# A change to a kernel

A Trainium2 kernel in Tile for eight cores. Each change is traced through the code before it is run; then its result is given, and at the end why.

## The inputs

From the reference program:

~~~python
kernel_name = 'mk_xattn_seq_d1_seqx_r4_c0a098'
~~~

The reference program's inputs, by name, type and shape, before any split over the cores:

~~~text
x: bfloat16 [2, 1024, 256]
ctx_768: bfloat16 [2, 154, 192]
L0_xattn_ln1_g: bfloat16 [256]
L0_xattn_ln1_b: bfloat16 [256]
L0_xattn_ln2_g: bfloat16 [256]
L0_xattn_ln2_b: bfloat16 [256]
L0_xattn_ln3_g: bfloat16 [256]
L0_xattn_ln3_b: bfloat16 [256]
L0_xattn_sa_wq: bfloat16 [256, 1024]
L0_xattn_sa_wk: bfloat16 [256, 1024]
L0_xattn_sa_wv: bfloat16 [256, 1024]
L0_xattn_sa_wo: bfloat16 [1024, 256]
L0_xattn_sa_bo: bfloat16 [256]
L0_xattn_ca_wq: bfloat16 [256, 1024]
L0_xattn_ca_wk: bfloat16 [192, 1024]
L0_xattn_ca_wv: bfloat16 [192, 1024]
L0_xattn_ca_wo: bfloat16 [1024, 256]
L0_xattn_ca_bo: bfloat16 [256]
L0_xattn_ff_w1: bfloat16 [256, 2048]
L0_xattn_ff_b1: bfloat16 [2048]
L0_xattn_ff_w2: bfloat16 [1024, 256]
L0_xattn_ff_b2: bfloat16 [256]
~~~

## The kernel

This version passes the check below.

~~~python
import contextlib
import functools
import concourse.bass as bass
from concourse import masks, mybir
from concourse.kernels.custom_comms.operand import DstId, remote_transfer
from concourse.libnrt import (
    TRN2_NUM_CORES_PER_NODE,
    PhysicalAddress,
    get_dma_mask_from_physical,
    logical_to_physical_core_id,
)
BF = mybir.dt.bfloat16
F32 = mybir.dt.float32
ACT = mybir.ActivationFunctionType
ALU = mybir.AluOpType
NODE = TRN2_NUM_CORES_PER_NODE
CHIP = [list(range(8))]
EPS = 1e-5
NH = 16
VW = 65
KW = 512
CW = KW + 2 * 4 * VW
XK = 2 * 154
XW = XK + 2 * 4 * VW
def input_shard_spec():
    return {
        "x": ("core_a", ("core_b", "hbm"), None),
        "ctx_768": ("core_a", None, None),
        "L0_xattn_ca_wk": (None, ("core_b", "hbm")),
        "L0_xattn_ca_wv": (None, ("core_b", "hbm")),
    }
@functools.cache
def phys_table(node):
    return tuple(logical_to_physical_core_id(lg, node, trn_type="TRN2") for lg in range(NODE))
@functools.cache
def routes(node, lg, targets):
    ps = phys_table(node)
    per = min(16, min(bin(get_dma_mask_from_physical(ps[lg], ps[t])).count("1") for t in targets)) // len(targets)
    taken, out = 0, []
    for t in targets:
        free = get_dma_mask_from_physical(ps[lg], ps[t]) & ~taken
        mine = [e for e in range(16) if free >> e & 1][:per]
        assert len(mine) == per
        m = sum(1 << e for e in mine)
        taken |= m
        out.append((t, m))
    return tuple(out)
def arms_n():
    return NODE if phys_table(0) == phys_table(1) else 4 * NODE
def send_to(node, lg, targets, src, dst_of):
    ps = phys_table(node)
    res = []
    for t, m in routes(node, lg, targets):
        pa = PhysicalAddress.from_phys(ps[t])
        dst, sem = dst_of(t)
        res.append(
            remote_transfer(
                dst_ids=[DstId(rid=pa.rid, pnc=pa.pnc)], dma_engine_mask=m, remote_sem=sem, src=src, dst=dst
            )
        )
    return res
def kernel(tc, ins, outs):
    nc = tc.nc
    I = {k.replace("L0_xattn_", ""): v for k, v in ins.items()}
    out = outs[0]
    SYNC = mybir.DependencyInfo(mybir.DependencyClass.Sync, mybir.DependencyReason.DATA)
    ENG = mybir.EngineType
    with (
        tc.sbuf_pool(name="const", bufs=1) as cp,
        tc.sbuf_pool(name="work", bufs=3) as wp,
        tc.psum_pool(name="psc", bufs=2) as pss,
        tc.psum_pool(name="psa", bufs=2) as psa,
        tc.psum_pool(name="psm", bufs=2) as psm,
        contextlib.ExitStack() as stack,
    ):
        x_sb = cp.tile([128, 2, 256], BF, name="x_sb")
        nc.sync.dma_start(out=x_sb[:], in_=I["x"].rearrange("o (t p) d -> p (o t) d", p=128))
        vec1 = cp.tile([4, 128], BF, name="vec1")
        for i, n in enumerate(("ln1_g", "ln1_b")):
            nc.scalar.dma_start(out=vec1[2 * i : 2 * i + 2, :], in_=I[n].rearrange("(a b) -> a b", b=128))
        wqkv = cp.tile([128, 3, 2, 1024], BF, name="wqkv")
        WQ = ("sa_wk", "sa_wq", "sa_wv")
        for lo, hi in ((0, 256), (256, 1024)):
            for j, n in enumerate(WQ):
                nc.sync.dma_start(out=wqkv[:, j, :, lo:hi], in_=I[n].rearrange("(k p) n -> p k n", p=128)[:, :, lo:hi])
        ctx_sb = cp.tile([77, 2, 192], BF, name="ctx_sb")
        cwk = cp.tile([96, 2, 256], BF, name="cwk")
        cwv = cp.tile([96, 2, 256], BF, name="cwv")
        nc.sync.dma_start(out=ctx_sb[:], in_=I["ctx_768"].rearrange("o (t p) d -> p (o t) d", p=77))
        nc.sync.dma_start(out=cwk[:], in_=I["ca_wk"].rearrange("(k p) n -> p k n", p=96))
        nc.sync.dma_start(out=cwv[:], in_=I["ca_wv"].rearrange("(k p) n -> p k n", p=96))
        vec2 = cp.tile([24, 128], BF, name="vec2")
        bo = cp.tile([128, 3, 256], BF, name="bo")
        wo = cp.tile([128, 8, 256], BF, name="wo")
        cwq = cp.tile([128, 2, 1024], BF, name="cwq")
        cwo = cp.tile([128, 8, 256], BF, name="cwo")
        w1 = cp.tile([128, 2, 2048], BF, name="w1")
        w2 = cp.tile([128, 8, 256], BF, name="w2")
        def late_loads(after):
            dmas = []
            for i, n in enumerate(("ln2_g", "ln2_b", "ln3_g", "ln3_b")):
                dmas.append((vec2[2 * i : 2 * i + 2, :], I[n].rearrange("(a b) -> a b", b=128)))
            dmas.append((vec2[8:24, :], I["ff_b1"].rearrange("(a b) -> a b", b=128)))
            for j, n in enumerate(("sa_bo", "ca_bo", "ff_b2")):
                dmas.append((bo[:, j], I[n][:].unsqueeze(0).to_broadcast([128, 256])))
            dmas += [
                (wo[:], I["sa_wo"].rearrange("(k p) n -> p k n", p=128)),
                (cwq[:], I["ca_wq"].rearrange("(k p) n -> p k n", p=128)),
                (cwo[:], I["ca_wo"].rearrange("(k p) n -> p k n", p=128)),
                (w1[:], I["ff_w1"].rearrange("(k p) n -> p k n", p=128)),
                (w2[:], I["ff_w2"].rearrange("(k p) n -> p k n", p=128)),
            ]
            for o, i in dmas:
                d = nc.sync.dma_start(out=o, in_=i)
                tc.add_manual_dep(d.ins, after.ins.name, SYNC, reason="after the exchange starts")
        warm = cp.tile([128, 512], BF, name="warm")
        nc.vector.memset(warm[:], 0.0)
        ident = cp.tile([128, 128], BF, name="ident")
        masks.make_identity(nc, ident[:])
        neghalf = cp.tile([128, 2], F32, name="neghalf")
        nc.gpsimd.memset(neghalf[:], -0.5)
        nc.scalar.preload_act_table(ACT.Exp)
        def ps1(shape, dt=F32):
            return psm.tile(shape, dt, tag="m", name="m")
        def heat(ap, n):
            for _ in range(n):
                nc.tensor.matmul(ap, lhsT=warm[:, 0:128], rhs=warm[:], start=True, stop=True, skip_group_check=True)
        def pacc():
            return psa.tile([128, 512], F32, tag="acc", name="acc")
        def psc():
            return pss.tile([128, 2, 512], F32, tag="sc", name="sc")
        vec1T = cp.tile([128, 4], F32, name="vec1T")
        vec2T = cp.tile([128, 24], F32, name="vec2T")
        def ln_stats(src, name):
            st = wp.tile([128, 6], F32, tag="st", name="st")
            nc.vector.bn_stats(out=st[:], in_=src)
            mv = wp.tile([128, 2], F32, tag="mv", name="mv")
            nc.vector.bn_aggr(out=mv[:], in_=st[:])
            ve = wp.tile([128, 1], F32, tag="ve", name="ve")
            nc.vector.tensor_scalar(out=ve[:], in0=mv[:, 1:2], scalar1=EPS, scalar2=None, op0=ALU.add)
            rs = wp.tile([128, 1], F32, tag="rs", name="rs")
            nc.gpsimd.tensor_tensor(out=rs[:], in0=ve[:], in1=neghalf[:, 0:1], op=ALU.pow)
            xh = wp.tile([128, 256], BF, tag="xh", name="xh")
            nc.vector.tensor_scalar(
                out=xh[:], in0=src, scalar1=mv[:, 0:1], scalar2=rs[:], op0=ALU.subtract, op1=ALU.mult
            )
            return xh
        def ln_stats2():
            mv = wp.tile([128, 2, 2], F32, tag="mv2", name="mv2")
            for t in range(2):
                st = wp.tile([128, 6], F32, tag="st", name="st")
                nc.vector.bn_stats(out=st[:], in_=x_sb[:, t])
                nc.vector.bn_aggr(out=mv[:, t], in_=st[:])
            ve = wp.tile([128, 2], F32, tag="ve2", name="ve2")
            nc.vector.tensor_scalar(out=ve[:], in0=mv[:, :, 1], scalar1=EPS, scalar2=None, op0=ALU.add)
            rs = wp.tile([128, 2], F32, tag="rs2", name="rs2")
            nc.gpsimd.tensor_tensor(out=rs[:], in0=ve[:], in1=neghalf[:], op=ALU.pow)
            res = []
            for t in range(2):
                xh = wp.tile([128, 256], BF, tag="xh", name="xh")
                nc.vector.tensor_scalar(out=xh[:], in0=x_sb[:, t], scalar1=mv[:, t, 0:1], scalar2=rs[:, t : t + 1],
                                        op0=ALU.subtract, op1=ALU.mult)
                res.append(xh)
            return res
        def ln_T(xh, g, b, hT, col, act=False):
            if act:
                tps = [ps1([128, 128], BF), psa.tile([128, 128], BF, tag="acc", name="acc")]
            else:
                tp = ps1([128, 2, 128], BF)
                tps = [tp[:, k] for k in range(2)]
            for k in range(2):
                nc.tensor.transpose(tps[k][:], xh[:, k * 128 : k * 128 + 128], ident[:])
            for k in range(2):
                o = hT[:, k, col : col + 128]
                if act and k:
                    nc.scalar.activation(out=o, in_=tps[k][:], func=ACT.Identity, scale=g[:, k : k + 1], bias=b[:, k : k + 1])
                else:
                    nc.vector.tensor_scalar(out=o, in0=tps[k][:], scalar1=g[:, k : k + 1], scalar2=b[:, k : k + 1],
                                            op0=ALU.mult, op1=ALU.add)
        qT = [cp.tile([128, 2, 256], BF, name=f"qT{c}") for c in range(4)]
        kv = [cp.tile([128, CW], BF, name=f"kv{c}") for c in range(4)]
        kvr = [[cp.tile([128, CW], BF, name=f"kvr{c}{i}") for i in range(3)] for c in range(4)]
        gath = [cp.tile([128, 7, 256], BF, name=f"gath{t}") for t in range(2)]
        hT = cp.tile([128, 2, 256], BF, name="hT")
        def kv_views(ap):
            kt = ap[:, 0:KW].rearrange("p (r n) -> p r n", r=2)
            va = ap[:, KW:CW].rearrange("p (t h e) -> p t h e", t=2, h=4)
            return kt, va
        for c in range(4):
            nc.gpsimd.memset(kv_views(kv[c])[1][:, :, :, 64:65], 1.0)
        kxo = cp.tile([128, XW], BF, name="kxo")
        kx = [cp.tile([128, XW], BF, name=f"kx{c}") for c in range(4)]
        def kx_views(ap):
            return (ap[:, 0:XK].rearrange("p (r n) -> p r n", r=2),
                    ap[0:77, XK:XW].rearrange("p (t h e) -> p t h e", t=2, h=4))
        def proj_k(c, j=0, dst=None, eng=None):
            kp = ps1([128, 2, 256]) if j == 0 else pacc()[:].rearrange("p (r n) -> p r n", r=2)
            for r in range(2):
                for k in range(2):
                    lo = c * 256 + r * 128
                    nc.tensor.matmul(kp[:, r], lhsT=wqkv[:, j, k, lo : lo + 128], rhs=hT[:, k],
                                     start=(k == 0), stop=(k == 1))
            if j == 0:
                nc.vector.tensor_copy(out=kv_views(kv[c])[0], in_=kp[:])
            elif c == 0:
                nc.scalar.copy(out=qT[c][:], in_=kp[:])
            else:
                nc.vector.tensor_copy(out=qT[c][:], in_=kp[:])
        def proj_v(c):
            va = kv_views(kv[c])[1]
            vp = ps1([128, 2, 256])
            for t in range(2):
                for k in range(2):
                    nc.tensor.matmul(vp[:, t], lhsT=hT[:, k, t * 128 : t * 128 + 128],
                                     rhs=wqkv[:, 2, k, c * 256 : c * 256 + 256], start=(k == 0), stop=(k == 1))
            src = vp[:].rearrange("p t (h e) -> p t h e", h=4)
            if c == 0:
                return nc.vector.tensor_copy(out=va[:, :, :, 0:64], in_=src)
            return nc.scalar.copy(out=va[:, :, :, 0:64], in_=src)
        ctxT = cp.tile([96, 2, 154], BF, name="ctxT")
        def f_vec2():
            vps = ps1([128, 24], BF)
            nc.tensor.transpose(vps[:], vec2[:], ident[0:24, 0:24])
            nc.vector.tensor_copy(out=vec2T[:], in_=vps[:])
        def f_ctxT():
            cps = ps1([96, 2, 2, 78], BF)
            for k in range(2):
                for t in range(2):
                    nc.tensor.transpose(cps[:, k, t, 0:77], ctx_sb[:, t, k * 96 : k * 96 + 96], ident[0:77, 0:77])
            nc.vector.tensor_copy(out=ctxT[:].rearrange("p k (t n) -> p k t n", t=2), in_=cps[:, :, :, 0:77])
        def f_k2():
            kp = ps1([128, 2, 154])
            for r in range(2):
                for k in range(2):
                    nc.tensor.matmul(kp[:, r], lhsT=cwk[:, k, r * 128 : r * 128 + 128],
                                     rhs=ctxT[:, k], start=(k == 0), stop=(k == 1))
            nc.vector.tensor_copy(out=kx_views(kxo)[0], in_=kp[:])
        def f_v2():
            vp = ps1([77, 2, 256])
            for t in range(2):
                for k in range(2):
                    nc.tensor.matmul(vp[:, t], lhsT=ctxT[:, k, t * 77 : t * 77 + 77], rhs=cwv[:, k],
                                     start=(k == 0), stop=(k == 1))
            nc.vector.tensor_copy(out=kx_views(kxo)[1][:, :, :, 0:64], in_=vp[:].rearrange("p t (h e) -> p t h e", h=4))
        class Chunk:
            def __init__(self, qsel, ksel, vsel, part, oT, c):
                self.q, self.k, self.v, self.part, self.oT, self.c = qsel, ksel, vsel, part, oT, c
                self.acc = None
                self.pts = {}
            def qk(self, u, items):
                n = len(items)
                part = self.part
                sc = psc()
                for s, (r, kt) in enumerate(items):
                    for hh in range(2):
                        lo = hh * 64
                        nc.tensor.matmul(sc[0:part, hh, s * 128 : s * 128 + 128],
                                         lhsT=self.k(r, kt)[lo : lo + 64], rhs=self.q(r)[lo : lo + 64],
                                         start=True, stop=True)
                pt = wp.tile([128, 2, 512], BF, tag="pt", name="pt", bufs=12)
                nc.scalar.activation(out=pt[0:part], in_=sc[0:part], func=ACT.Exp, scale=0.125)
                self.pts[u] = (pt, items)
            def pv(self, u, last=False):
                first = self.acc is None
                if first:
                    self.acc = pacc()
                pt, items = self.pts.pop(u)
                for s, (r, kt) in enumerate(items):
                    for hh in range(2):
                        idx = r * 2 + hh
                        nc.tensor.matmul(self.acc[:, idx * VW : idx * VW + VW],
                                         lhsT=pt[0 : self.part, hh, s * 128 : s * 128 + 128], rhs=self.v(r, kt, hh),
                                         start=first, stop=last and s >= len(items) - 2, skip_group_check=True)
                        first = False
            def norm(self):
                a = self.acc[:, 0 : 4 * VW].rearrange("p (h e) -> p h e", e=VW)
                rr = wp.tile([128, 4], F32, tag="r", name="r")
                nc.vector.reciprocal(out=rr[:], in_=a[:, :, 64])
                self.o = wp.tile([128, 256], BF, tag="o", name="o")
                nc.vector.tensor_tensor(
                    out=self.o[:].rearrange("p (h e) -> p h e", e=64), in0=a[:, :, 0:64],
                    in1=rr[:].unsqueeze(2).to_broadcast([128, 4, 64]), op=ALU.mult,
                )
            def trans(self):
                tp = ps1([128, 2, 128], BF)
                for j in range(2):
                    nc.tensor.transpose(tp[:, j], self.o[:, j * 128 : j * 128 + 128], ident[:])
                nc.vector.tensor_copy(out=self.oT[:, 2 * self.c : 2 * self.c + 2], in_=tp[:])
        def self_chunk(t, c, oT):
            def src(kt):
                return kv_views(kv[c][:] if kt < 2 else kvr[c][kt // 2 - 1][:])
            return Chunk(
                lambda r: qT[c][:, r, t * 128 : t * 128 + 128],
                lambda r, kt: src(kt)[0][:, r, (kt % 2) * 128 : (kt % 2) * 128 + 128],
                lambda r, kt, hh: src(kt)[1][:, kt % 2, r * 2 + hh],
                128, oT, c,
            )
        def cross_chunk(c, q2T, oT):
            return Chunk(
                lambda r: q2T[:, 2 * c + r],
                lambda r, kt: kx_views(kx[c])[0][:, r, kt * 77 : kt * 77 + 77],
                lambda r, kt, hh: kx_views(kx[c])[1][:, kt, 2 * r + hh],
                77, oT, c,
            )
        ops = {}
        def out_proj_a(key, oT, w, n=6):
            ops[key] = ps1([128, 256])
            for j in range(n):
                nc.tensor.matmul(ops[key][:], lhsT=oT[:, j], rhs=w[:, j], start=(j == 0), stop=False)
        def out_proj_b(key, oT, w, res, dst, n=6):
            ps = ops.pop(key)
            for j in range(n, 8):
                nc.tensor.matmul(ps[:], lhsT=oT[:, j], rhs=w[:, j], start=False, stop=(j == 7))
            nc.vector.tensor_tensor(out=dst, in0=ps[:], in1=res, op=ALU.add)
        def T(shape, dt, name):
            return [cp.tile(shape, dt, name=f"{name}{t}") for t in range(2)]
        xb, x1, x1b, x2, x2b = (T([128, 256], F32, n) for n in ("xb", "x1", "x1b", "x2", "x2b"))
        oT, oT2, q2T, fT = (T([128, 8, 128], BF, n) for n in ("oT", "oT2", "q2T", "fT"))
        h2T, h3T = (T([128, 2, 128], BF, n) for n in ("h2T", "h3T"))
        y = T([128, 256], BF, "y")
        ge = [[cp.tile([128, 512], F32, name=f"ge{t}{g}") for g in range(2)] for t in range(2)]
        def p_out1a(t):
            nc.gpsimd.tensor_tensor(out=xb[t][:], in0=x_sb[:, t], in1=bo[:, 0], op=ALU.add)
            out_proj_a((1, t), oT[t], wo)
        def p_out1b(t):
            out_proj_b((1, t), oT[t], wo, xb[t][:], x1[t][:])
        xh2, xh3 = {}, {}
        def p_ln2a(t):
            xh2[t] = ln_stats(x1[t][:], "2")
            nc.gpsimd.tensor_tensor(out=x1b[t][:], in0=x1[t][:], in1=bo[:, 1], op=ALU.add)
        def p_ln2b(t):
            ln_T(xh2[t], vec2T[:, 0:2], vec2T[:, 2:4], h2T[t], 0, act=t == 1)
        qps = {}
        def p_q2h(t, g, n):
            qps[t, g] = ps1([128, 4, 128])
            heat(qps[t, g][:].rearrange("p a b -> p (a b)"), n)
        def p_q2(t, g):
            qp = qps[t, g] if (t, g) in qps else ps1([128, 4, 128])
            for j in range(4):
                for k in range(2):
                    nc.tensor.matmul(qp[:, j], lhsT=cwq[:, k, (4 * g + j) * 128 : (4 * g + j) * 128 + 128],
                                     rhs=h2T[t][:, k], start=(k == 0), stop=(k == 1))
            if t:
                nc.scalar.copy(out=q2T[t][:, 4 * g : 4 * g + 4], in_=qp[:])
            else:
                nc.vector.tensor_copy(out=q2T[t][:, 4 * g : 4 * g + 4], in_=qp[:])
        def p_out2a(t):
            out_proj_a((2, t), oT2[t], cwo)
        def p_out2b(t):
            out_proj_b((2, t), oT2[t], cwo, x1b[t][:], x2[t][:])
        def p_ln3a(t):
            xh3[t] = ln_stats(x2[t][:], "3")
            nc.gpsimd.tensor_tensor(out=x2b[t][:], in0=x2[t][:], in1=bo[:, 2], op=ALU.add)
        def p_ln3b(t):
            ln_T(xh3[t], vec2T[:, 4:6], vec2T[:, 6:8], h3T[t], 0, act=t == 1)
        fps = {}
        def p_gate(t, g):
            ps = pacc()
            for j in range(4):
                m = 4 * g + j
                for k in range(2):
                    nc.tensor.matmul(ps[:, j * 128 : j * 128 + 128], lhsT=w1[:, k, 1024 + m * 128 : 1152 + m * 128],
                                     rhs=h3T[t][:, k], start=(k == 0), stop=(k == 1))
            for j in range(4):
                m = 4 * g + j
                nc.scalar.activation(out=ge[t][g][:, j * 128 : j * 128 + 128], in_=ps[:, j * 128 : j * 128 + 128],
                                     func=ACT.Gelu, bias=vec2T[:, 16 + m : 17 + m])
        def p_a(t, g):
            if t not in fps:
                fps[t] = psc()
            for j in range(4):
                m = 4 * g + j
                ps = fps[t][:, g, j * 128 : j * 128 + 128]
                for k in range(2):
                    nc.tensor.matmul(ps, lhsT=w1[:, k, m * 128 : m * 128 + 128], rhs=h3T[t][:, k],
                                     start=(k == 0), stop=(k == 1))
            for j in range(4):
                m = 4 * g + j
                nc.vector.scalar_tensor_tensor(out=fT[t][:, m], in0=fps[t][:, g, j * 128 : j * 128 + 128],
                                               scalar=vec2T[:, 8 + m : 9 + m], in1=ge[t][g][:, j * 128 : j * 128 + 128],
                                               op0=ALU.add, op1=ALU.mult)
        def p_ff2(t):
            ps = ps1([128, 256])
            for m in range(8):
                nc.tensor.matmul(ps[:], lhsT=fT[t][:, m], rhs=w2[:, m], start=(m == 0), stop=(m == 7))
            nc.vector.tensor_tensor(out=y[t][:], in0=ps[:], in1=x2b[t][:], op=ALU.add)
        LOC = [(r, kt) for kt in range(2) for r in range(2)]
        REM = [[(r, kt) for kt in (2 * i, 2 * i + 1) for r in range(2)] for i in (2, 1, 3)]
        S = {(t, c): self_chunk(t, c, oT[t]) for t in range(2) for c in range(4)}
        X = {(t, c): cross_chunk(c, q2T[t], oT2[t]) for t in range(2) for c in range(4)}
        cc = stack.enter_context(
            tc.collective(replica_groups=CHIP, shared_outs=[k[:] for k in sum(kvr, []) + kx + gath], sems=12)
        )
        CH = [(t, c) for t in range(2) for c in range(4)]
        order = tc.manual_schedule(engines={ENG.PE, ENG.Activation})
        with order:
            wps = psc()
            heat(wps[:, 0], 9)
            vps = ps1([128, 4], BF)
            nc.tensor.transpose(vps[:], vec1[:], ident[0:4, 0:4])
            nc.vector.tensor_copy(out=vec1T[:], in_=vps[:])
            xh = ln_stats2()
            nc.gpsimd.memset(kxo[:], 1.0)
            ln_T(xh[0], vec1T[:, 0:2], vec1T[:, 2:4], hT, 0, act=True)
            ln_T(xh[1], vec1T[:, 0:2], vec1T[:, 2:4], hT, 128, act=True)
            gate = None
            pend = []
            for c in range(4):
                for part in range(3):
                    if part == 0:
                        proj_k(c)
                    elif part == 1:
                        proj_k(c, 1)
                    else:
                        g = proj_v(c)
                        if c == 3:
                            gate = g
                        pend += [(0, c), (1, c)]
                    if part != 1 and (c or part == 2) and part != 2 and pend:
                        k = pend.pop(0)
                        S[k].qk(0, LOC)
                    elif part == 2 and c and pend:
                        k = pend.pop(0)
                        S[k].qk(0, LOC)
            f_ctxT()
            for k, f in zip(pend, (f_k2, f_v2)):
                S[k].qk(0, LOC)
                f()
            assert len(pend) == 2
            S[CH[0]].pv(0)
            S[CH[1]].pv(0)
        late_loads(gate)
        for arm in tc.SwitchCoreId([ENG.Pool], n=arms_n()):
            lg, node = arm.logical, arm.node_id_4 & 1
            me = lg % 4
            def own(c):
                if c < 4:
                    to = {lg ^ 1: (kvr[c][0][:], cc.sems[5 + c].sem), lg ^ 2: (kvr[c][1][:], cc.sems[c].sem)}
                else:
                    to = {t: (kx[me][:], cc.sems[9 if t != lg ^ 2 else 4].sem) for t in (lg, lg ^ 1, lg ^ 2)}
                cc.remote_dma_fused(send_to(node, lg, tuple(to), kv[c][:] if c < 4 else kxo[:], to.get))
            def forward(c):
                src = kvr[c][1] if c < 4 else kx[me ^ 2]
                dst = kvr[c][2] if c < 4 else src
                cc.wait_inc(cc.sems[c], 8 if c < 4 else 5, acquire=[src[:]])
                cc.remote_dma_fused(send_to(node, lg, (lg ^ 1,), src[:], lambda t: (dst[:], cc.sems[5 + c].sem)))
            for f, c in ((own, 0), (own, 1), (own, 2), (forward, 0), (own, 3), (forward, 1), (own, 4), (forward, 2),
                         (forward, 3), (forward, 4)):
                f(c)
        for c in range(4):
            cc.wait_inc(cc.sems[5 + c], 24, acquire=[kvr[c][0][:], kvr[c][2][:]])
        cc.wait_inc(cc.sems[9], 26, acquire=[k[:] for k in kx])
        fill1 = [None, lambda: p_out1a(0), lambda: p_out1b(0), lambda: p_ln2a(0), None, lambda: p_ln2b(0),
                 lambda: p_q2(0, 0), lambda: p_q2(0, 1)]
        fills = {(3, 2): [f_vec2], (4, 2): fill1}
        with tc.manual_schedule(engines={ENG.PE, ENG.Activation}):
            units = [(i, u) for i in range(8) for u in (1, 2, 3)]
            queue = []
            trans = []
            def finish_unit(i):
                n, u = units[i]
                ch = S[CH[n]]
                if u == 2 and 0 < n < 7:
                    S[CH[n + 1]].pv(0)
                ch.pv(u, last=(u == 3))
                if u == 3:
                    ch.norm()
                    trans.append((i + 1, ch))
                while trans and trans[0][0] <= i:
                    trans.pop(0)[1].trans()
            for i, (n, u) in enumerate(units):
                S[CH[n]].qk(u, REM[u - 1])
                queue += fills.pop((n, u), [])
                if i >= 2:
                    finish_unit(i - 2)
                if queue:
                    f = queue.pop(0)
                    if f:
                        f()
            assert not queue
            finish_unit(len(units) - 2)
            X[0, 0].qk(0, LOC)
            finish_unit(len(units) - 1)
            X[0, 1].qk(0, LOC)
            def cross_done(t, c):
                X[t, c].pv(0, last=True)
                X[t, c].norm()
            p_out1a(1)
            cross_done(0, 0)
            trans.pop(0)[1].trans()
            assert not trans
            X[0, 2].qk(0, LOC)
            p_out1b(1)
            p_ln2a(1)
            cross_done(0, 1)
            X[0, 0].trans()
            X[0, 3].qk(0, LOC)
            cross_done(0, 2)
            X[0, 1].trans()
            cross_done(0, 3)
            p_q2h(1, 0, 2)
            p_ln2b(1)
            p_q2(1, 0)
            X[0, 2].trans()
            X[1, 0].qk(0, LOC)
            p_q2(1, 1)
            X[0, 3].trans()
            X[1, 1].qk(0, LOC)
            p_out2a(0)
            p_out2b(0)
            p_ln3a(0)
            cross_done(1, 0)
            X[1, 2].qk(0, LOC)
            cross_done(1, 1)
            X[1, 0].trans()
            X[1, 3].qk(0, LOC)
            X[1, 1].trans()
            cross_done(1, 2)
            p_ln3b(0)
            X[1, 2].trans()
            p_out2a(1)
            cross_done(1, 3)
            p_gate(0, 0)
            X[1, 3].trans()
            p_out2b(1)
            p_ln3a(1)
            p_gate(0, 1)
            p_a(0, 0)
            p_a(0, 1)
            p_ln3b(1)
            p_gate(1, 0)
            p_gate(1, 1)
            p_ff2(0)
            p_a(1, 0)
            p_a(1, 1)
            p_ff2(1)
        for arm in tc.SwitchCoreId([ENG.Pool, ENG.SP], n=arms_n()):
            lg, node = arm.logical, arm.node_id_4 & 1
            r, root = lg % 8, lg - lg % 8
            if r:
                for t in range(2):
                    cc.remote_dma_fused(
                        send_to(node, lg, (root,), y[t][:], lambda _: (gath[t][:, r - 1], cc.sems[10 + t].sem))
                    )
            else:
                cc.wait_entry_barrier(synchronizes=[gath[t][:] for t in range(2)])
                for t in range(2):
                    cc.wait_inc(cc.sems[10 + t], 3 * 16 + 4 * 8, acquire=[gath[t][:]])
                for t in range(2):
                    o = out.rearrange("b (c t p) d -> t p (b c) d", t=2, p=128)[t]
                    nc.sync.dma_start(out=o[:, 0], in_=y[t][:])
                    nc.sync.dma_start(out=o[:, 1:8], in_=gath[t][:])
~~~

## The check

Each version is built for the chip and then run in the instruction-level simulator with its race detector on. The run must end, and the outputs must be finite and agree with the reference within bounds. A version can fail by a data race, a semaphore race, a deadlock, NaN or inf, wrong values, a read of memory that it has not written, or a refusal by the build. The simulator fills memory that was never written with NaN and refuses most reads of bytes that still belong to an earlier tile. Tile gives a tile its slot at its first write; tiles of one tag take their slots in the order in which the code first writes them, while other ready work may be reordered; a deadlock over slots is found when the kernel is built.

## Change 1, to the kernel above

~~~diff
--- before.py
+++ after.py
@@ -68,9 +68,9 @@
     with (
         tc.sbuf_pool(name="const", bufs=1) as cp,
         tc.sbuf_pool(name="work", bufs=3) as wp,
-        tc.psum_pool(name="psc", bufs=2) as pss,
-        tc.psum_pool(name="psa", bufs=2) as psa,
-        tc.psum_pool(name="psm", bufs=2) as psm,
+        tc.psum_pool(name="psc", bufs=3) as pss,
+        tc.psum_pool(name="psa", bufs=1) as psa,
+        tc.psum_pool(name="psm", bufs=1) as psm,
         contextlib.ExitStack() as stack,
     ):
         x_sb = cp.tile([128, 2, 256], BF, name="x_sb")
@@ -136,9 +136,9 @@
             nc.vector.bn_stats(out=st[:], in_=src)
             mv = wp.tile([128, 2], F32, tag="mv", name="mv")
             nc.vector.bn_aggr(out=mv[:], in_=st[:])
+            rs = wp.tile([128, 1], F32, tag="rs", name="rs")
             ve = wp.tile([128, 1], F32, tag="ve", name="ve")
             nc.vector.tensor_scalar(out=ve[:], in0=mv[:, 1:2], scalar1=EPS, scalar2=None, op0=ALU.add)
-            rs = wp.tile([128, 1], F32, tag="rs", name="rs")
             nc.gpsimd.tensor_tensor(out=rs[:], in0=ve[:], in1=neghalf[:, 0:1], op=ALU.pow)
             xh = wp.tile([128, 256], BF, tag="xh", name="xh")
             nc.vector.tensor_scalar(
@@ -151,9 +151,9 @@
                 st = wp.tile([128, 6], F32, tag="st", name="st")
                 nc.vector.bn_stats(out=st[:], in_=x_sb[:, t])
                 nc.vector.bn_aggr(out=mv[:, t], in_=st[:])
+            rs = wp.tile([128, 2], F32, tag="rs2", name="rs2")
             ve = wp.tile([128, 2], F32, tag="ve2", name="ve2")
             nc.vector.tensor_scalar(out=ve[:], in0=mv[:, :, 1], scalar1=EPS, scalar2=None, op0=ALU.add)
-            rs = wp.tile([128, 2], F32, tag="rs2", name="rs2")
             nc.gpsimd.tensor_tensor(out=rs[:], in0=ve[:], in1=neghalf[:], op=ALU.pow)
             res = []
             for t in range(2):
@@ -162,20 +162,20 @@
                                         op0=ALU.subtract, op1=ALU.mult)
                 res.append(xh)
             return res
-        def ln_T(xh, g, b, hT, col, act=False):
-            if act:
-                tps = [ps1([128, 128], BF), psa.tile([128, 128], BF, tag="acc", name="acc")]
+        def ln_T(xh, g, b, hT, col, pool=None, act=()):
+            if act == (1,):
+                tps = [ps1([128, 128], BF)[:], psa.tile([128, 128], BF, tag="acc", name="acc")[:]]
             else:
-                tp = ps1([128, 2, 128], BF)
+                tp = pool or ps1([128, 2, 128], BF)
                 tps = [tp[:, k] for k in range(2)]
             for k in range(2):
-                nc.tensor.transpose(tps[k][:], xh[:, k * 128 : k * 128 + 128], ident[:])
+                nc.tensor.transpose(tps[k], xh[:, k * 128 : k * 128 + 128], ident[:])
             for k in range(2):
                 o = hT[:, k, col : col + 128]
-                if act and k:
-                    nc.scalar.activation(out=o, in_=tps[k][:], func=ACT.Identity, scale=g[:, k : k + 1], bias=b[:, k : k + 1])
+                if k in act:
+                    nc.scalar.activation(out=o, in_=tps[k], func=ACT.Identity, scale=g[:, k : k + 1], bias=b[:, k : k + 1])
                 else:
-                    nc.vector.tensor_scalar(out=o, in0=tps[k][:], scalar1=g[:, k : k + 1], scalar2=b[:, k : k + 1],
+                    nc.vector.tensor_scalar(out=o, in0=tps[k], scalar1=g[:, k : k + 1], scalar2=b[:, k : k + 1],
                                             op0=ALU.mult, op1=ALU.add)
         qT = [cp.tile([128, 2, 256], BF, name=f"qT{c}") for c in range(4)]
         kv = [cp.tile([128, CW], BF, name=f"kv{c}") for c in range(4)]
@@ -208,12 +208,12 @@
                 nc.vector.tensor_copy(out=qT[c][:], in_=kp[:])
         def proj_v(c):
             va = kv_views(kv[c])[1]
-            vp = ps1([128, 2, 256])
+            vp = psc()[:, 0].rearrange("p (t n) -> p t n", t=2)
             for t in range(2):
                 for k in range(2):
                     nc.tensor.matmul(vp[:, t], lhsT=hT[:, k, t * 128 : t * 128 + 128],
                                      rhs=wqkv[:, 2, k, c * 256 : c * 256 + 256], start=(k == 0), stop=(k == 1))
-            src = vp[:].rearrange("p t (h e) -> p t h e", h=4)
+            src = vp.rearrange("p t (h e) -> p t h e", h=4)
             if c == 0:
                 return nc.vector.tensor_copy(out=va[:, :, :, 0:64], in_=src)
             return nc.scalar.copy(out=va[:, :, :, 0:64], in_=src)
@@ -304,14 +304,14 @@
             )
         ops = {}
         def out_proj_a(key, oT, w, n=6):
-            ops[key] = ps1([128, 256])
+            ops[key] = psc()[:, 0, 0:256] if key[1] else ps1([128, 256])[:]
             for j in range(n):
-                nc.tensor.matmul(ops[key][:], lhsT=oT[:, j], rhs=w[:, j], start=(j == 0), stop=False)
+                nc.tensor.matmul(ops[key], lhsT=oT[:, j], rhs=w[:, j], start=(j == 0), stop=False)
         def out_proj_b(key, oT, w, res, dst, n=6):
             ps = ops.pop(key)
             for j in range(n, 8):
-                nc.tensor.matmul(ps[:], lhsT=oT[:, j], rhs=w[:, j], start=False, stop=(j == 7))
-            nc.vector.tensor_tensor(out=dst, in0=ps[:], in1=res, op=ALU.add)
+                nc.tensor.matmul(ps, lhsT=oT[:, j], rhs=w[:, j], start=False, stop=(j == 7))
+            nc.vector.tensor_tensor(out=dst, in0=ps, in1=res, op=ALU.add)
         def T(shape, dt, name):
             return [cp.tile(shape, dt, name=f"{name}{t}") for t in range(2)]
         xb, x1, x1b, x2, x2b = (T([128, 256], F32, n) for n in ("xb", "x1", "x1b", "x2", "x2b"))
@@ -329,21 +329,23 @@
             xh2[t] = ln_stats(x1[t][:], "2")
             nc.gpsimd.tensor_tensor(out=x1b[t][:], in0=x1[t][:], in1=bo[:, 1], op=ALU.add)
         def p_ln2b(t):
-            ln_T(xh2[t], vec2T[:, 0:2], vec2T[:, 2:4], h2T[t], 0, act=t == 1)
-        qps = {}
-        def p_q2h(t, g, n):
-            qps[t, g] = ps1([128, 4, 128])
-            heat(qps[t, g][:].rearrange("p a b -> p (a b)"), n)
-        def p_q2(t, g):
-            qp = qps[t, g] if (t, g) in qps else ps1([128, 4, 128])
-            for j in range(4):
-                for k in range(2):
-                    nc.tensor.matmul(qp[:, j], lhsT=cwq[:, k, (4 * g + j) * 128 : (4 * g + j) * 128 + 128],
-                                     rhs=h2T[t][:, k], start=(k == 0), stop=(k == 1))
-            if t:
-                nc.scalar.copy(out=q2T[t][:, 4 * g : 4 * g + 4], in_=qp[:])
-            else:
-                nc.vector.tensor_copy(out=q2T[t][:, 4 * g : 4 * g + 4], in_=qp[:])
+            ln_T(xh2[t], vec2T[:, 0:2], vec2T[:, 2:4], h2T[t], 0, act=(1,) if t else ())
+        def p_q2(t, g, heats=0):
+            qp = psc()[:, 0] if t and g == 0 else ps1([128, 512])[:]
+            heat(qp, heats)
+            def mms():
+                for j in range(4):
+                    for k in range(2):
+                        nc.tensor.matmul(qp[:, j * 128 : j * 128 + 128],
+                                         lhsT=cwq[:, k, (4 * g + j) * 128 : (4 * g + j) * 128 + 128],
+                                         rhs=h2T[t][:, k], start=(k == 0), stop=(k == 1))
+                o = q2T[t][:, 4 * g : 4 * g + 4]
+                src = qp.rearrange("p (j n) -> p j n", j=4)
+                if t and g == 0:
+                    nc.scalar.copy(out=o, in_=src)
+                else:
+                    nc.vector.tensor_copy(out=o, in_=src)
+            return mms
         def p_out2a(t):
             out_proj_a((2, t), oT2[t], cwo)
         def p_out2b(t):
@@ -352,33 +354,43 @@
             xh3[t] = ln_stats(x2[t][:], "3")
             nc.gpsimd.tensor_tensor(out=x2b[t][:], in0=x2[t][:], in1=bo[:, 2], op=ALU.add)
         def p_ln3b(t):
-            ln_T(xh3[t], vec2T[:, 4:6], vec2T[:, 6:8], h3T[t], 0, act=t == 1)
+            ln_T(xh3[t], vec2T[:, 4:6], vec2T[:, 6:8], h3T[t], 0, act=(1,) if t else ())
         fps = {}
-        def p_gate(t, g):
-            ps = pacc()
-            for j in range(4):
-                m = 4 * g + j
-                for k in range(2):
-                    nc.tensor.matmul(ps[:, j * 128 : j * 128 + 128], lhsT=w1[:, k, 1024 + m * 128 : 1152 + m * 128],
-                                     rhs=h3T[t][:, k], start=(k == 0), stop=(k == 1))
-            for j in range(4):
-                m = 4 * g + j
-                nc.scalar.activation(out=ge[t][g][:, j * 128 : j * 128 + 128], in_=ps[:, j * 128 : j * 128 + 128],
-                                     func=ACT.Gelu, bias=vec2T[:, 16 + m : 17 + m])
-        def p_a(t, g):
-            if t not in fps:
-                fps[t] = psc()
-            for j in range(4):
-                m = 4 * g + j
-                ps = fps[t][:, g, j * 128 : j * 128 + 128]
-                for k in range(2):
-                    nc.tensor.matmul(ps, lhsT=w1[:, k, m * 128 : m * 128 + 128], rhs=h3T[t][:, k],
-                                     start=(k == 0), stop=(k == 1))
-            for j in range(4):
-                m = 4 * g + j
-                nc.vector.scalar_tensor_tensor(out=fT[t][:, m], in0=fps[t][:, g, j * 128 : j * 128 + 128],
-                                               scalar=vec2T[:, 8 + m : 9 + m], in1=ge[t][g][:, j * 128 : j * 128 + 128],
-                                               op0=ALU.add, op1=ALU.mult)
+        def p_gate(t, g, heats=0):
+            if t:
+                ps = psc()[:, 0]
+            else:
+                if (t, 1) not in fps:
+                    fps[t, 1] = psc()
+                ps = fps[t, 1][:, g]
+            heat(ps, heats)
+            def mms():
+                for j in range(4):
+                    m = 4 * g + j
+                    for k in range(2):
+                        nc.tensor.matmul(ps[:, j * 128 : j * 128 + 128], lhsT=w1[:, k, 1024 + m * 128 : 1152 + m * 128],
+                                         rhs=h3T[t][:, k], start=(k == 0), stop=(k == 1))
+            def gelu():
+                for j in range(4):
+                    m = 4 * g + j
+                    nc.scalar.activation(out=ge[t][g][:, j * 128 : j * 128 + 128], in_=ps[:, j * 128 : j * 128 + 128],
+                                         func=ACT.Gelu, bias=vec2T[:, 16 + m : 17 + m])
+            return mms, gelu
+        def p_a(t):
+            ps = psc()
+            for g in range(2):
+                for j in range(4):
+                    m = 4 * g + j
+                    for k in range(2):
+                        nc.tensor.matmul(ps[:, g, j * 128 : j * 128 + 128], lhsT=w1[:, k, m * 128 : m * 128 + 128],
+                                         rhs=h3T[t][:, k], start=(k == 0), stop=(k == 1))
+            def mul():
+                for m in range(8):
+                    g, j = divmod(m, 4)
+                    nc.vector.scalar_tensor_tensor(out=fT[t][:, m], in0=ps[:, g, j * 128 : j * 128 + 128],
+                                                   scalar=vec2T[:, 8 + m : 9 + m], in1=ge[t][g][:, j * 128 : j * 128 + 128],
+                                                   op0=ALU.add, op1=ALU.mult)
+            return mul
         def p_ff2(t):
             ps = ps1([128, 256])
             for m in range(8):
@@ -401,34 +413,24 @@
             nc.vector.tensor_copy(out=vec1T[:], in_=vps[:])
             xh = ln_stats2()
             nc.gpsimd.memset(kxo[:], 1.0)
-            ln_T(xh[0], vec1T[:, 0:2], vec1T[:, 2:4], hT, 0, act=True)
-            ln_T(xh[1], vec1T[:, 0:2], vec1T[:, 2:4], hT, 128, act=True)
-            gate = None
-            pend = []
+            ln_T(xh[0], vec1T[:, 0:2], vec1T[:, 2:4], hT, 0)
+            ln_T(xh[1], vec1T[:, 0:2], vec1T[:, 2:4], hT, 128, act=(0, 1),
+                 pool=psa.tile([128, 2, 128], BF, tag="acc", name="acc"))
+            def pair(c):
+                for t in range(2):
+                    S[t, c].qk(0, LOC)
             for c in range(4):
-                for part in range(3):
-                    if part == 0:
-                        proj_k(c)
-                    elif part == 1:
-                        proj_k(c, 1)
-                    else:
-                        g = proj_v(c)
-                        if c == 3:
-                            gate = g
-                        pend += [(0, c), (1, c)]
-                    if part != 1 and (c or part == 2) and part != 2 and pend:
-                        k = pend.pop(0)
-                        S[k].qk(0, LOC)
-                    elif part == 2 and c and pend:
-                        k = pend.pop(0)
-                        S[k].qk(0, LOC)
-            f_ctxT()
-            for k, f in zip(pend, (f_k2, f_v2)):
-                S[k].qk(0, LOC)
-                f()
-            assert len(pend) == 2
-            S[CH[0]].pv(0)
-            S[CH[1]].pv(0)
+                if c == 0:
+                    proj_k(0)
+                proj_k(c, 1)
+                gate = proj_v(c)
+                if c < 3:
+                    proj_k(c + 1)
+                else:
+                    f_ctxT()
+                    f_k2()
+                pair(c)
+            f_v2()
         late_loads(gate)
         for arm in tc.SwitchCoreId([ENG.Pool], n=arms_n()):
             lg, node = arm.logical, arm.node_id_4 & 1
@@ -450,90 +452,102 @@
         for c in range(4):
             cc.wait_inc(cc.sems[5 + c], 24, acquire=[kvr[c][0][:], kvr[c][2][:]])
         cc.wait_inc(cc.sems[9], 26, acquire=[k[:] for k in kx])
-        fill1 = [None, lambda: p_out1a(0), lambda: p_out1b(0), lambda: p_ln2a(0), None, lambda: p_ln2b(0),
-                 lambda: p_q2(0, 0), lambda: p_q2(0, 1)]
-        fills = {(3, 2): [f_vec2], (4, 2): fill1}
         with tc.manual_schedule(engines={ENG.PE, ENG.Activation}):
-            units = [(i, u) for i in range(8) for u in (1, 2, 3)]
-            queue = []
-            trans = []
-            def finish_unit(i):
-                n, u = units[i]
-                ch = S[CH[n]]
-                if u == 2 and 0 < n < 7:
-                    S[CH[n + 1]].pv(0)
-                ch.pv(u, last=(u == 3))
-                if u == 3:
-                    ch.norm()
-                    trans.append((i + 1, ch))
-                while trans and trans[0][0] <= i:
-                    trans.pop(0)[1].trans()
-            for i, (n, u) in enumerate(units):
-                S[CH[n]].qk(u, REM[u - 1])
-                queue += fills.pop((n, u), [])
-                if i >= 2:
-                    finish_unit(i - 2)
+            order = [(t, c) for t in (0, 1, "x") for c in range(4)]
+            chunk = {k: X[0, k[1]] if k[0] == "x" else S[k] for k in order}
+            units, pvs = [], []
+            for k in order:
+                us = (0,) if k[0] == "x" else (1, 2, 3)
+                if k[0] != "x":
+                    pvs.append((k, 0, len(units), False))
+                for u in us:
+                    pvs.append((k, u, len(units), u == us[-1]))
+                    units.append((k, u))
+            fills = {
+                (0, 2): [f_vec2],
+                (0, 3): [lambda: p_out1a(0), lambda: (p_out1b(0), p_ln2a(0)), None, lambda: p_ln2b(0),
+                         lambda: p_q2(0, 0)(), lambda: p_q2(0, 1)()],
+                (1, 3): [lambda: (p_out1b(1), p_ln2a(1))],
+            }
+            queue, trans = [], []
+            def batch(avail):
+                ready = trans[:]
+                trans.clear()
+                for ch, _ in ready:
+                    ch.trans()
+                while pvs and pvs[0][2] <= avail:
+                    k, u, _, last = pvs.pop(0)
+                    chunk[k].pv(u, last=last)
+                    if last:
+                        chunk[k].norm()
+                        trans.append((chunk[k], k))
+                        if k == (1, 3):
+                            p_out1a(1)
+                        break
+                for _, k in ready:
+                    queue.extend(fills.pop(k, []))
                 if queue:
                     f = queue.pop(0)
                     if f:
                         f()
-            assert not queue
-            finish_unit(len(units) - 2)
-            X[0, 0].qk(0, LOC)
-            finish_unit(len(units) - 1)
-            X[0, 1].qk(0, LOC)
-            def cross_done(t, c):
-                X[t, c].pv(0, last=True)
-                X[t, c].norm()
-            p_out1a(1)
-            cross_done(0, 0)
-            trans.pop(0)[1].trans()
+            for i in range(0, len(units), 2):
+                for k, u in units[i : i + 2]:
+                    chunk[k].qk(u, LOC if k[0] == "x" else REM[u - 1])
+                batch(i)
+                if len([p for p in pvs if p[2] <= i]) > 2:
+                    batch(i)
+            while pvs:
+                batch(len(units))
+            assert not fills and not queue, (fills, queue)
+            q20 = p_q2(1, 0, 2)
+            p_ln2b(1)
+            q20()
+            trans.pop(0)[0].trans()
             assert not trans
-            X[0, 2].qk(0, LOC)
-            p_out1b(1)
-            p_ln2a(1)
-            cross_done(0, 1)
-            X[0, 0].trans()
-            X[0, 3].qk(0, LOC)
-            cross_done(0, 2)
-            X[0, 1].trans()
-            cross_done(0, 3)
-            p_q2h(1, 0, 2)
-            p_ln2b(1)
-            p_q2(1, 0)
-            X[0, 2].trans()
+            p_q2(1, 1)()
+            def cross_done(c):
+                X[1, c].pv(0, last=True)
+                X[1, c].norm()
             X[1, 0].qk(0, LOC)
-            p_q2(1, 1)
-            X[0, 3].trans()
             X[1, 1].qk(0, LOC)
             p_out2a(0)
             p_out2b(0)
             p_ln3a(0)
-            cross_done(1, 0)
+            cross_done(0)
             X[1, 2].qk(0, LOC)
-            cross_done(1, 1)
             X[1, 0].trans()
+            cross_done(1)
             X[1, 3].qk(0, LOC)
+            nc.scalar.preload_act_table(ACT.Gelu)
             X[1, 1].trans()
-            cross_done(1, 2)
+            cross_done(2)
             p_ln3b(0)
             X[1, 2].trans()
             p_out2a(1)
-            cross_done(1, 3)
-            p_gate(0, 0)
+            cross_done(3)
+            gs = [p_gate(0, g) for g in range(2)]
+            gs[0][0]()
             X[1, 3].trans()
             p_out2b(1)
             p_ln3a(1)
-            p_gate(0, 1)
-            p_a(0, 0)
-            p_a(0, 1)
+            gs[1][0]()
+            gs[0][1]()
+            gs[1][1]()
+            mul = p_a(0)
+            mul()
+            g0 = p_gate(1, 0)
             p_ln3b(1)
-            p_gate(1, 0)
-            p_gate(1, 1)
+            g0[0]()
+            g0[1]()
+            g1 = p_gate(1, 1)
+            g1[0]()
+            g1[1]()
             p_ff2(0)
-            p_a(1, 0)
-            p_a(1, 1)
+            p_a(1)()
             p_ff2(1)
+        for t in range(2):
+            o = out.rearrange("b (c t p) d -> t p (b c) d", t=2, p=128)[t]
+            nc.scalar.dma_start(out=o[:, 0], in_=y[t][:])
         for arm in tc.SwitchCoreId([ENG.Pool, ENG.SP], n=arms_n()):
             lg, node = arm.logical, arm.node_id_4 & 1
             r, root = lg % 8, lg - lg % 8
@@ -548,5 +562,4 @@
                     cc.wait_inc(cc.sems[10 + t], 3 * 16 + 4 * 8, acquire=[gath[t][:]])
                 for t in range(2):
                     o = out.rearrange("b (c t p) d -> t p (b c) d", t=2, p=128)[t]
-                    nc.sync.dma_start(out=o[:, 0], in_=y[t][:])
                     nc.sync.dma_start(out=o[:, 1:8], in_=gath[t][:])
~~~

### Trace

1. Hunks in the diff's order.
- Pools: `psc` 2→3, `psa` 2→1, `psm` 2→1 buffers.
- `ln_stats`, `ln_stats2`: the `rs` tile call moves above `ve`.
- `ln_T`: optional `pool` tile; `act` becomes a tuple of k values.
- `proj_v`: output moves from tag "m" to half of an "sc" tile.
- `out_proj_a/b`: "sc" when `key[1]` is 1, tag "m" when it is 0.
- `p_q2`, `p_gate`, `p_a`: return closures; outputs in "sc" or "m".
- First schedule: new order, all local QKs there, no local PV.
- Second schedule: `batch` replaces `finish_unit`; the X[0,c] chunks join the units; a Gelu table preload is added.
- Output: every core stores its own `y[t]` from the scalar queue.

2. PSUM space. An "sc" tile is [128, 2, 512] fp32, which is 4096 B or two banks. Three of them take 6 banks, "acc" takes 1 and "m" takes 1. That is 8, exactly the eight 2 KiB banks the Trainium skill gives in its PSUM page. It fits with none spare, so every "m" tile now shares one slot.

3. Moved `rs` calls. A slot is taken at first write, and `rs` is still first written by the gpsimd `pow` after `ve`. Nothing changes.

4. First schedule, "m" and "acc". In PE order: `vps` (m, copied out), `ln_T(xh[0])` (m, two DVE reads), `ln_T(xh[1])` (acc, two ACT reads), `proj_k(0)` (m), `proj_k(0, 1)` (acc, ACT copy), `proj_v(0)` (sc), `proj_k(1)` (m), then `pair(0)`. Each tile has all its matmuls written before its one consumer, and the next user of the slot comes after that. The end of the block, `f_ctxT`, `f_k2`, `pair(3)`, `f_v2`, has the same shape. No tile here is left open across another of its tag.

5. Operands in that block. `psc()[:, 0]` is [128, 512], and the rearrange with t=2 gives [128, 2, 256], so `vp[:, t]` is 256 columns within one bank. The group for t=0 ends before the `start` for t=1 clears the bank's bits. `gate` is still the instruction `proj_v(3)` returns.

6. "pt" has 12 slots. The first block leaves 8 live (u=0 of eight chunks). Chunk n owns units 3n to 3n+2, and its PV thresholds are 3n, 3n, 3n+1, 3n+2. By hand:
- i=0: QK 0,1 makes 10; PV of chunk 0 u0,u1 leaves 8.
- i=2: 10; u2,u3 leaves 8; chunk 0 goes to `trans`.
- i=4: 10; transpose chunk 0; chunk 1 u0,u1,u2 leaves 7.
- i=6: 9; chunk 1 u3 leaves 8; two ready PVs remain, not more than 2.
- i=8: 10; transpose chunk 1; chunk 2 all four leaves 6.

The peak is 10, under 12. Slots are freed out of order, but the scheduler takes them from a free pool. The question of running out of "pt" is answered by these counts.

7. "acc" with one slot. A chunk's accumulator opens at its u0 PV and closes at `norm`. `pvs` goes chunk by chunk and `norm` runs right after the `last` PV, before the next chunk's PV, so two accumulators are never open at once.

8. "m" in the second schedule: does any "m" tile stay open while another is asked for? Continuing:
- i=10: transpose chunk 2 (m, copied out); chunk 3 u0 (9), u1 (9), u2 (10); `fills[(0, 2)]` queues `f_vec2`, which runs (m, copied out).
- i=12: nothing to transpose; chunk 3 u3 (11) is last, `norm`, and `trans` = [chunk 3].
- i=14: `ch.trans()` for chunk 3 (m, copied out). Chunk 4, which is (1,0), has thresholds 12, 12, 13, 14, all at most 14, so all four PVs run, `norm` follows, and `trans` = [chunk 4]. Then `fills[(0, 3)]` is queued and its first entry, `p_out1a(0)`, runs.

9. `p_out1a(0)` calls `out_proj_a((1, t), oT[t], wo)` with t=0, so `ops[key] = psc()[:, 0, 0:256] if key[1] else ps1([128, 256])[:]` takes the `ps1` branch: tag "m", its only slot. Six matmuls with `stop=False` write it. It is read only in `out_proj_b`, after matmuls j=6 and 7, by `nc.vector.tensor_tensor(out=dst, in0=ps, in1=res, op=ALU.add)`.

10. i=16. After QK of units 16 and 17, `batch(16)` begins with `for ch, _ in ready: ch.trans()`, and `ready` holds chunk 4. `trans` is untouched by the diff: `tp = ps1([128, 2, 128], BF)`, tag "m". Its first PE transpose needs the one "m" slot, still held by `ops[(1, 0)]`. Only after that transpose, and after the PVs of chunk 5, does the queue pop `(p_out1b(0), p_ln2a(0))`, which holds the last accessors of `ops[(1, 0)]`.

11. Can the scheduler reorder out of this? The block is `tc.manual_schedule(engines={ENG.PE, ENG.Activation})`, so PE keeps the written order. The transpose waits for the slot's release; the release waits for the j=6,7 matmuls behind it on PE. That is a cycle. The before version had the same overlap with two "m" slots, where one tile could stay open while transposes used the other. The `ps1` choice for t=0 with `psm` at 1 removes that room.

12. Could the queue differ so that `p_out1b(0)` comes at i=14? One entry is popped per `batch` call, and the second call needs more than 2 ready PVs. At i=14 the next thresholds are 15, so there is no second call. The cycle stands on all cores, since this code is outside any core switch.

13. Remaining places, briefly. `p_out1a(1)` uses "sc", so the open tile of t=1 does not hold "m". `p_out2a(0)` and `p_out2b(0)` are adjacent. X[0,0] and X[0,1] at i=24 read `q2T[0]` columns 0 to 3, written by `p_q2(0, 0)` at i=22; `p_q2(0, 1)` at i=24 precedes the rest. `preload_act_table(ACT.Gelu)` follows the last Exp, that of X[1,3]. Whether `out` is private to each core for the new scalar stores is not shown.

14. Weighing. The slot cycle in steps 9 to 11 is certain on every schedule and arises while the kernel is built, before any data moves. The unseen placement of `out` could matter only in a run. The forecast is a deadlock over the single "m" slot, between the transpose of chunk (1,0) and the open projection of t=0.

Verdict before the run: it deadlocks (chance of passing: 4 in 100).

### Result

The version deadlocked.

~~~text
concourse.bass_interp.DeadlockException: Deadlock detected!
Tile m_8541 (needed by I-8542, InstMatmult from kernel.py::287) is waiting for a slot of tag 'm' (without tag= or offset=, a tile's tag is its name) of pool 'psm' (bufs=1); all of that tag's slots are held by m_8512.
If the tiles on a line above must be live at the same time, raise bufs= for their tag or give some of them another tag.
Core 0, ins I-8543, InstMatmult from kernel.py::287 deadlocked waiting for instruction I-8542, InstMatmult from kernel.py::287 to start in instruction I-8543
Core 0, ins I-8544, InstTensorCopy from kernel.py::288 deadlocked waiting for instruction I-8542, InstMatmult from kernel.py::287 to complete in instruction I-8544
Core 0, ins I-8544, InstTensorCopy from kernel.py::288 deadlocked waiting for instruction I-8543, InstMatmult from kernel.py::287 to complete in instruction I-8544
Core 0, ins I-8546, InstMatmult from kernel.py::271 deadlocked waiting for instruction I-8543, InstMatmult from kernel.py::287 to start in instruction I-8546
Core 0, ins I-8547, InstMatmult from kernel.py::271 deadlocked waiting for instruction I-8546, InstMatmult from kernel.py::271 to start in instruction I-8547
Core 0, ins I-8548, InstMatmult from kernel.py::271 deadlocked waiting for instruction I-8546, InstMatmult from kernel.py::271 to start in instruction I-8548
Core 0, ins I-8549, InstMatmult from kernel.py::271 deadlocked waiting for instruction I-8548, InstMatmult from /opt
~~~

## Trying a fix

Steps 9 to 11 found this fault: `m_8512` is the open `ops[(1, 0)]`, and `m_8541`, first needed by I-8542 at line 287, is the `trans` tile of chunk (1,0). Giving `ops[(1, 0)]` an "sc" slot, as t=1 already has, keeps the split projection.

~~~diff
--- before.py
+++ after.py
@@ -305,5 +305,5 @@
         ops = {}
         def out_proj_a(key, oT, w, n=6):
-            ops[key] = psc()[:, 0, 0:256] if key[1] else ps1([128, 256])[:]
+            ops[key] = psc()[:, 0, 0:256] if key != (2, 0) else ps1([128, 256])[:]
             for j in range(n):
                 nc.tensor.matmul(ops[key], lhsT=oT[:, j], rhs=w[:, j], start=(j == 0), stop=False)
~~~

The transpose at i=16 finds "m" free. `ops[(1, 0)]` holds one of three "sc" slots from i=14 to i=16, leaving two for the QKs, each freed by its own exp. PSUM stays at eight banks. `p_out2a(0)` keeps "m" and is closed at once by `p_out2b(0)`. The counts of "pt" do not change. What remains is a hidden second fault, chiefly the new scalar stores to `out` on every core. Chance of passing: 87 in 100.

The patched version passed the check.

The run confirms that with `ops[(1, 0)]` on "sc" the block schedules, and that no second fault shows, the scalar stores included; the patched version was not run on a chip. The patch cures the fault. It gives up one of the three "sc" slots between i=14 and i=16, leaving two for the QKs. Popping both halves in one entry of `fills` would also do, at the cost of their split.

## Why change 1 failed

The rule comes from code and message: with one slot, and PE held to its written order by `tc.manual_schedule`, no PE instruction that accesses the open tile, or that one of its accesses waits for, may stand behind the next tile's first write on PE. In the kernel before the change two things protected t=0: no transpose fell between `p_out1a(0)` and `p_out1b(0)`, and `psm` had two slots.

On a chip. The build stops while the instructions are being ordered, so no program exists and nothing reaches a chip.

The trace in hindsight. Steps 8 to 11 decided it, and the cycle they named is the one reported. Recounted, the thresholds 12, 12, 13, 14, the pops at i=14 and i=16, the "pt" peak of 10 and the 8 banks hold.

Step 11 is false in "The before version had the same overlap with two "m" slots". For t=0 there, `p_out1a(0)` ran at i=14 after chunk 3's transpose and `p_out1b(0)` at i=15, while chunk 4's transpose came at i=17. The overlap existed for t=1, where `trans.pop(0)[1].trans()` stood between the halves. Two details are also wrong and change nothing: the `ln_T` tiles of step 4 have two reads, not one consumer, and in step 10 only u0 to u2 of chunk 5 run at i=16, since its u3 has threshold 17.

Step 13 left open whether `out` is private to each core. The patched version keeps those scalar stores and passes, so they do no harm in the check.

To carry over. When a change cuts the slots of a tag or reorders the work, follow the written order of each in-order engine. Wherever a tile takes a slot, count the tiles of that tag whose release needs an instruction further down on that engine. They must be fewer than the slots; with one slot there may be none.
